# A change to a kernel

A Trainium2 kernel in raw Bass. Each change is traced through the code before it is run; then its result is given, and at the end why.

## The inputs

From the reference program:

~~~python
kernel_name = 'mk_gnn_resnorm_d2_gnn_r16_10d177'
~~~

The reference program's inputs, by name, type and shape:

~~~text
x: float32 [6250, 128]
src: int32 [206250]
dst: int32 [206250]
edge_type_4: int32 [206250]
edge_weight: float32 [206250]
L0_gnn_W1: float32 [4, 128, 128]
L0_gnn_b1: float32 [128]
L0_gnn_W2: float32 [4, 128, 128]
L0_gnn_b2: float32 [128]
L0_gnn_W3: float32 [4, 128, 128]
L0_gnn_b3: float32 [128]
L1_gnn_W: float32 [128, 128]
L1_gnn_att_src: float32 [2, 64]
L1_gnn_att_dst: float32 [2, 64]
L1_gnn_bias: float32 [128]
~~~

## The kernel

This version passes the check below. Parts that the changes do not touch are left out, as marked.

~~~python
from contextlib import ExitStack
import concourse.bass as bass
from concourse import mybir
F32, BF16 = mybir.dt.float32, mybir.dt.bfloat16
I32, U32, U16 = mybir.dt.int32, mybir.dt.uint32, mybir.dt.uint16
ALU = mybir.AluOpType
ACT = mybir.ActivationFunctionType
AX = mybir.AxisListType
P = 128
N_NODES, D, N_EDGES, N_TYPES, HEADS = 6250, 128, 206250, 4, 2
HC = D // HEADS
NB = -(-N_NODES // P)
# ... lines 13 to 15 left out
COLS = -(-N_EDGES // P)
# ... lines 17 to 24 left out
EDGES_PAD = P * COLS
BIG = 2.0 ** 100
NO_NODE = -1.0
class Plan:
    def __init__(self, tiles, part, ring):
        self.tiles, self.part, self.ring = tiles, part, ring
        per = tiles * P
        most = (N_EDGES + NB * (per - 1)) // per
        self.steps = -(-most // part)
        self.groups = self.steps * part
        self.step_tiles = tiles * part
        self.slots = self.groups * tiles
        self.shift = per.bit_length() - 1
GAT = Plan(tiles=4, part=1, ring=8)
# ... lines 39 to 44 left out
class Turns:
    def __init__(self, steps, ring):
        self.steps, self.ring = steps, ring
SORT = Turns(COLS // SPAN, 4)
CH = 4
CCOLS = COLS // CH
CSPANS = SORT.steps // CH
TURN = SPAN
RING_TURNS = 3
RING = RING_TURNS * TURN
RB = 117
# ... lines 56 to 61 stand in the diff
DONE_FROM = (3 * CSTEPS + CCOLS) // GP
BATCHES = [range(0, 1)] + [range(n + 1, n + 1 + GP) for n in range(0, NB - 1, GP)]
NBATCH = len(BATCHES)
ROLL = 8
GAT_GROUPS = EDGES_PAD // (GAT.tiles * P)
AHEAD = BW - 2
# ... lines 68 to 70 left out
assert CCOLS == CSPANS * TURN and CSTEPS >= CCOLS + BW + 1 and GRP.steps % 3 == 0
assert GP * (DONE_FROM + 1) == 3 * CSTEPS + CCOLS + 1 and DONE_FROM + NBATCH < GRP.steps and NB % GP == 1
class Step:
    def __init__(self, plan, base, i=None):
        self.plan, self.base, self.i = plan, base, i
    def live(self, lag):
        return self.i is not None or 0 <= self.base + lag < self.plan.steps
    def slot(self, lag):
        return (self.base + lag) % self.plan.ring
    def at(self, lag, times=1, plus=0):
        c = (self.base + lag) * times + plus
        return c if self.i is None else self.i * (self.plan.ring * times) + c
    def landed(self, lag, earlier=0, dmas=1):
        c = 16 * dmas * ((self.base + lag) // self.plan.ring + 1 + earlier)
        return c if self.i is None else self.i * (16 * dmas) + c
def run_steps(eng, plan, behind, ahead, body, last=0):
    whole = (plan.steps - ahead - behind - last) // plan.ring
    start, end = behind, behind + whole * plan.ring
    for q in range(-ahead, start):
        body(Step(plan, q))
    with eng.Fori(0, whole) as i:
        for j in range(plan.ring):
            body(Step(plan, start + j, i))
    for q in range(end, plan.steps + behind):
        body(Step(plan, q))
def wait_apart(eng, sem, value, count):
    eng.wait_ge(sem, value)
    eng.sem_inc(count, 1)
class Chain:
    def __init__(self, eng, sem):
        self.eng, self.sem, self.n = eng, sem, 0
# ... lines 102 to 109 left out
def gnn_kernel(nc, x, src, dst, etype, weight, w1, b1, w2, b2, w3, b3, w_gat, att_src, att_dst,
               bias_gat, out):
    ctx = ExitStack()
    with ctx:
        def sb(name, shape, dt=F32, scope=ctx):
            return scope.enter_context(nc.sbuf_tensor(name, shape, dt))
        def sem(name):
            return ctx.enter_context(nc.semaphore(name))
        gcn_slots = nc.dram_tensor("gcn_slots", [SLOT_TILES * P, PARTS], BF16).ap()
        counted = nc.dram_tensor("counted", [P, 1], F32).ap()
        by_dst = [nc.dram_tensor(f"by_dst_{n}", [EDGES_PAD + GAT.tiles * P, 1], dt).ap()
# ... lines 121 to 129 left out
        before = sb("before", [P, P])
        ones = sb("ones", [P, P])
        zeros = sb("zeros", [P, NBINS], BF16)
        w_all = sb("w_all", [P, 3, N_TYPES * D])
        w_att = sb("w_att", [P, D])
# ... lines 135 to 137 left out
        pad_row = sb("pad_row", [1, ROW])
        att_tmp = sb("att_tmp", [P, 2, D])
        bias = sb("bias", [P, 4, D])
        att = sb("att", [P, 2, D])
# ... lines 142 to 148 stand in the diff
        gat_base = sb("gat_base", [P, GAT.groups])
        xs = sb("xs", [P, NB, D])
        nodeT = sb("nodeT", [P, GP, P])
        node = nodeT[:, 2:GP, :]
        rows = sb("rows", [P, 4, N_TYPES * D])
        tile_col = sb("tile_col", [RB, CH * 4])
        iota_n = sb("iota_n", [P, CSTEPS])
        sort = ExitStack()
        src_i = sb("src_i", [P, COLS], I32, sort)
# ... lines 158 to 163 left out
        dst_next = sb("dst_next", [P, 1], I32, sort)
        pads = [sb(f"pads{n}", [P, GAT.tiles], dt, sort) for n, dt in (("src", I32), ("dst", F32))]
# ... lines 166 to 175 left out
        most = sb("most", [BW, 1], F32, sort)
# ... lines 177 to 184 left out
        ended = sb("ended", [NB, CH, CSTEPS], F32, sort)
# ... lines 186 to 215 left out
        place = sb("place", [P, COLS], F32, tail)
        others = sb("others", [P, 2, P], F32, tail)
        below = sb("below", [P, P], F32, tail)
        base = sb("base", [P, 2], F32, tail)
        at_stage = sb("at_stage", [P, SPAN], U32, tail)
        rec_stage = sb("rec_stage", [P, SPAN, PARTS], BF16, tail)
        pair_stage = [sb(f"pair_stage{n}", [P, SPAN], dt, tail)
                      for n, dt in (("src", I32), ("dst", F32))]
        tail.close()
        sort.close()
        loaded = ExitStack()
        sel = sb("sel", [RB, CH * 4, CCOLS], F32, loaded)
        loaded.close()
        acc_all = sb("acc", [P, NB + GP - 1, GAT_W])
        acc = acc_all[:, 0:NB, :]
        loaded = ExitStack()
        tiles = sb("tiles", [RB, CH * 4, P * PARTS], BF16, loaded)
        field = sb("field", [RB, 2, 3, 4 * P], F32, loaded)
        part_u = sb("part_u", [RB, 3, 4 * P], U16, loaded)
        loaded.close()
        z = sb("z", [P, NB, D])
        part_0 = sb("part_0", [RB, P], U16)
        stats = sb("stats", [P, NB, 6])
        mv = sb("mv", [P, NB, 2])
# ... lines 240 to 255 stand in the diff
        a_lo = sb("a_lo", [P, R, T])
        a_roll = sb("a_roll", [P, ROLL, T, ROW])
        a_rows = sb("a_rows", [P, R, T, ROW])
        a_miss = sb("a_miss", [P, 4, T, P], BF16)
# ... lines 260 to 273 left out
        wide = ctx.enter_context(nc.psum_tensor("wide", [P, 2, HEADS, T, P], F32))
        bank += [wide[:, k // 2, k % 2, :, :].rearrange("p t e -> p (t e)") for k in range(4)]
        s_const, s_fill, s_chain = sem("s_const"), sem("s_fill"), sem("s_chain")
# ... lines 277 to 289 left out
        s_idx, s_rec = sem("s_idx"), sem("s_rec")
        s_idx0, s_flip0, s_field0, s_quarter = sem("s_idx0"), sem("s_flip0"), sem("s_field0"), sem("s_quarter")
        s_tiled, s_starts = sem("s_tiled"), sem("s_starts")
        s_gen, s_gend, s_gst, s_gsc = (sem(n) for n in ("s_gen", "s_gend", "s_gst", "s_gsc"))
# ... lines 294 to 300 stand in the diff
        s_tm = sem("s_tm")
        s_tr = sem("s_tr")
        s_tw = [sem(f"s_tw{k}") for k in range(4)]
        s_ln, s_ln2 = sem("s_ln"), sem("s_ln2")
# ... lines 305 to 310 left out
        sa = {n: sem(f"sa_{n}") for n in ("lo", "miss", "cand", "T", "hotT", "scale", "node", "p", "msg",
                                          "pv", "add", "max", "m1", "m2", "m3", "m4", "m5", "e1", "e2",
                                          "e3", "pair")}
        s_ag = [sem(f"s_ag{k}") for k in range(R)]
        s_src = sem("s_src")
# ... lines 316 to 322 stand in the diff
            return bank[2 - j % 2][:, 256:256 + GAT.tiles * 2 * HEADS]
        def pv_ps(j):
            return bank[1 + j % 2][:, 0:HEADS * (HC + 1)]
        acc_v = acc[:, :, 0:HEADS * (HC + 1)].rearrange("p b (h c) -> p b h c", h=HEADS)
        def sums_of(j):
            return bank[(2, 3, 5)[j % 3]]
        def spread(ap, shape):
            return ap.to_broadcast(shape)
# ... lines 331 to 335 left out
        def turns(layer, n):
            return NB + (layer - 1) * NBATCH + n
        def plane_bank(c, n):
            return bank[(3 * c + n) % 8]
        def of_block(q, lag):
            return q.i is not None or 0 <= q.base + lag < NB
        block = ctx.enter_context(nc.Block())
# ... lines 343 to 345 left out
        def _(sp):
# ... lines 347 to 405 left out
            groups = by_dst[0][0:EDGES_PAD, 0].rearrange("(n g p t) -> n p g t", n=CSPANS, p=P, t=GAT.tiles)
            planes = src_plane[:, :].rearrange("p (n g t) -> p n g t", n=CSPANS, t=GAT.tiles)
            for n in range(CSPANS):
                sp.dma_start(planes[:, n, :, :], groups[n]).then_inc(s_src, 16)
# ... lines 410 to 417 left out
            def body(q):
                if q.live(2):
                    group = sp.value_load(gat_at[0:1, bass.ds(q.at(2), 1), 0], min_val=0, max_val=GAT_GROUPS - 1)
                    if q.live(2 - R):
                        wait_apart(sp, sa["cand"], q.at(2 - R, 1, 1), s_apart)
                    sp.dma_start(e_dst[:, q.slot(2), :].unsqueeze(1), dst_groups[:, bass.ds(group, 1), :]
                                 ).then_inc(s_el[q.slot(2)], 16)
                if q.live(0):
                    tile = sp.value_load(gat_at[0:1, bass.ds(q.at(0), 1), 0], min_val=0, max_val=GAT_GROUPS - 1)
                    slot = sp.value_load(gat_at[0:1, bass.ds(q.at(0), 1), 1], min_val=0, max_val=ROLL - 1)
                    if q.live(-R):
                        wait_apart(sp, sa["msg"], q.at(-R, 1, 1), s_apart)
                    wait_apart(sp, s_land, tile + (3 * CH * CCOLS + 1), s_apart)
                    sp.dma_start(a_rows[:, q.slot(0), :, :].rearrange("p t k -> p (t k)").unsqueeze(1),
                                 a_roll[:, bass.ds(slot, 1), :, :].rearrange("p g t k -> p g (t k)")
                                 ).then_inc(s_ag[q.slot(0)], 16)
# ... lines 434 to 444 left out
        def _(pool):
# ... lines 446 to 449 left out
            nc.gpsimd.memset(ones[:, :], 1.0).then_inc(s_const, 1)
            pool.wait_ge(s_const, 1)
            nc.gpsimd.affine_select(out=ident[:, :], in_=ones[:, :], compare_op=ALU.is_equal, fill=0.0,
                                    base=0, pattern=[[1, P]], channel_multiplier=-1)
            nc.gpsimd.affine_select(out=before[:, :], in_=ones[:, :], compare_op=ALU.is_gt, fill=0.0,
                                    base=0, pattern=[[1, P]], channel_multiplier=-1).then_inc(s_const, 1)
# ... lines 456 to 464 left out
            def body(q):
                if not q.live(0):
                    return
                k = q.slot(0)
                wait_apart(pool, s_run, q.at(0, 1, 1), s_apart)
                wait_apart(pool, s_at2, q.at(0, 1, 1), s_apart)
                if q.live(-1):
                    wait_apart(pool, s_wrote, q.at(-1, 16, 16), s_apart)
                pool.indirect_dma_start(
                    out=gcn_slots, out_offset=bass.IndirectOffsetOnAxis(ap=at_u[:, k:k + 1], axis=0),
                    in_=run[:, k, :], in_offset=None).then_inc(s_wrote, 16)
            pool.wait_ge(s_pads, 96)
            run_steps(pool, SORT, 1, 0, body)
            def place_all(first_op, key, cols, starts_at):
# ... lines 479 to 482 left out
                def done(ins, i=None):
# ... lines 484 to 487 left out
                    wait_apart(pool, s_gen, count if i is None else i * loop_ops + count, s_apart)
# ... lines 489 to 492 left out
                with pool.Fori(0, BW) as i:
# ... lines 494 to 506 left out
                    wait_apart(pool, s_gend, i * 32 + (16 + s_gend_from[0]), s_apart)
                    pool.dma_start(others[:, 0, :], counted.rearrange("p o -> (p o)").partition_broadcast(P)
                                   ).then_inc(s_gend, 16)
                    wait_apart(pool, s_gend, i * 32 + (32 + s_gend_from[0]), s_apart)
# ... lines 511 to 529 left out
            pool.wait_ge(s_wrote, 16 * SORT.steps)
# ... lines 531 to 533 left out
            with pool.Else():
                s_gend_from = [0]
                pool.wait_ge(s_starts, 1)
                nc.gpsimd.affine_select(out=below[:, :], in_=ones[:, :], compare_op=ALU.is_gt, fill=0.0,
                                        base=0, pattern=[[-1, P]], channel_multiplier=1).then_inc(s_gen, 1)
# ... lines 539 to 548 left out
                with pool.Fori(0, COLS // SPAN) as i:
                    at = bass.ds(i * SPAN, SPAN)
                    nc.gpsimd.tensor_copy(at_stage[:, :], place[:, at]).then_inc(s_gst, 1)
# ... lines 552 to 554 left out
                    wait_apart(pool, s_gst, i * (PARTS + 1) + (PARTS + 1), s_apart)
# ... lines 556 to 559 left out
                    wait_apart(pool, s_gsc, i * (16 * SPAN) + (64 + 16 * SPAN), s_apart)
                place_all(ops, dst_hi[:, :, 0], slice(0, COLS), None)
                with pool.Fori(0, COLS // SPAN) as i:
                    at = bass.ds(i * SPAN, SPAN)
                    nc.gpsimd.tensor_copy(at_stage[:, :], place[:, at]).then_inc(s_gst, 1)
                    for n, tile in enumerate((src_i, dst_f)):
                        nc.gpsimd.tensor_copy(pair_stage[n][:, :], tile[:, at]).then_inc(s_gst, 1)
                    wait_apart(pool, s_gst, i * 3 + ((PARTS + 1) * SORT.steps + 3), s_apart)
                    for n in range(2):
                        for c in range(SPAN):
                            pool.indirect_dma_start(
                                out=by_dst[n], out_offset=bass.IndirectOffsetOnAxis(
# ... lines 572 to 574 left out
                    wait_apart(pool, s_wrote, i * (32 * SPAN) + (16 * SORT.steps + 32 * SPAN), s_apart)
                pool.sem_inc(s_paired, 1)
            def pass_landed(layer, n):
                q, u = divmod(n, len(FOURS))
                tiles_n = len(FOURS[u])
                pool.wait_ge(s_g[u], 16 * tiles_n * (SORT.steps * layer + q + 1))
                pool.sem_inc(s_land, tiles_n)
            for layer in range(3):
# ... lines 583 to 589 stand in the diff
                        pool.wait_ge(s_idx0, 1)
                    if (q == 1 or c and u == 0) and not layer:
                        pool.wait_ge(s_idx, c + 1)
                    for low, high in SUBS:
                        steps = CSTEPS * c + u * TURN + high + 1 - RING + AHEAD
                        if u < RING_TURNS:
# ... lines 596 to 602 stand in the diff
                            pool.indirect_dma_start(
                                out=g_rows[:, tile % RING, :], out_offset=None, in_=gcn_tables[layer % 2],
                                in_offset=bass.IndirectOffsetOnAxis(ap=at, axis=0),
                            ).then_inc(s_g[t // 4], 16)
# ... lines 607 to 609 left out
                pass_landed(layer, SORT.steps * len(FOURS) - 1)
# ... lines 611 to 615 left out
            def rolled(g):
                return 3 * 16 * SORT.steps * len(FOURS[g % ROLL]) + 16 * T * (g // ROLL + 1)
            for g in range(GAT_GROUPS):
                if g >= ROLL:
                    need = pool.value_load(gat_need[0:1, g - ROLL:g - ROLL + 1], min_val=1, max_val=GAT.steps)
                    wait_apart(pool, sa["cand"], need, s_apart)
# ... lines 622 to 627 left out
                if g:
                    wait_apart(pool, s_g[(g - 1) % ROLL], rolled(g - 1), s_land)
            wait_apart(pool, s_g[(GAT_GROUPS - 1) % ROLL], rolled(GAT_GROUPS - 1), s_land)
        @block.scalar
        def _(act):
# ... lines 633 to 635 left out
            nc.scalar.copy(dst_hi[:, :, :], spread(tmp_f[:, :].bitcast(I32).unsqueeze(2), two)).then_inc(s_wide, 1)
            act.wait_ge(s_key, 2)
            nc.scalar.copy(src_hi[:, :, :], spread(src_lo[:, :].unsqueeze(2), two)).then_inc(s_wide, 1)
# ... lines 639 to 652 left out
            def span_body(q):
# ... lines 654 to 656 left out
                if of_block(q, -2):
                    b = q.at(-2)
                    act.wait_ge(s_tm, q.at(-2, 1, 1))
                    if of_block(q, -6):
                        act.wait_ge(s_tw[q.slot(-2)], q.landed(-6))
                    nc.scalar.activation(rows[:, q.slot(-2), :], bank[5][:, :], ACT.Copy,
                                         scale=inv_deg[:, bass.ds(b, 1)]).then_inc(s_tr, 1)
# ... lines 664 to 689 left out
                if of_block(q, -1):
                    act.wait_ge(s_tT, q.at(-1, 1, 1))
                    nc.scalar.copy(nodeT[:, q.slot(-1) % 2, :], bank[6][:, P:2 * P]).then_inc(s_tc, 1)
                if of_block(q, 0):
                    nc.scalar.copy(node[:, q.slot(0) % 2, :].unsqueeze(1), xs[:, bass.ds(q.at(0), 1), :]
                                   ).then_inc(s_node, 1)
            run_steps(act, SORT, 6, 3, span_body)
            for c in range(CH):
                steps = slice(c * CSTEPS, (c + 1) * CSTEPS)
                for n, plane in ((1, rec_lo), (2, rec_w)):
                    act.wait_ge(s_flip, 3 * c + n + 1)
                    nc.scalar.copy(plane[:, steps], plane_bank(c, n)[:, 0:CSTEPS]).then_inc(s_rec, 1)
# ... lines 702 to 704 left out
                cs = slice(blocks.start, blocks.stop)
                act.wait_ge(s_ln, n + 1)
                nc.scalar.sqrt(mv[:, cs, 1], mv[:, cs, 1]).then_inc(s_ln2, 1)
            def gat_rows(n):
# ... lines 709 to 768 stand in the diff
                    nc.scalar.activation(a_hotT[:, q.slot(2) % 2, :, :], wide[:, q.slot(2) % 2, 0, :, :],
                                         ACT.Identity, bias=1.0, scale=1.0 / BIG).then_inc(sa["hotT"], 1)
                if q.live(4):
                    j, w = q.slot(4), q.slot(4) % 2
                    act.wait_ge(sa["miss"], q.at(4, 1, 1))
                    nc.scalar.activation(a_hot[:, j, :, :], a_miss[:, j % 4, :, :], ACT.Identity,
                                         bias=1.0, scale=-1.0)
                    if q.live(2):
                        act.wait_ge(sa["T"], q.at(2, 1, 1))
                    act.wait_ge(s_ag[j], q.landed(4))
                    for t in range(T):
                        for h in range(HEADS):
                            last = nc.scalar.activation(
                                a_cand[:, w, h, t, :], a_miss[:, j % 4, t, :], ACT.Identity, scale=-BIG,
                                bias=a_rows[:, j, t, ROW - HEADS + h:ROW - HEADS + h + 1])
                    last.then_inc(sa["cand"], 1)
                if q.live(2):
                    act.wait_ge(sa["m4"], q.at(2, 1, 1))
                    nc.scalar.activation(a_scale[:, q.slot(2), :], a_drop[:, q.slot(2), :], ACT.Exp
                                         ).then_inc(sa["scale"], 1)
                if q.live(0):
                    act.wait_ge(sa["e3"], q.at(0, 1, 1))
                    if q.live(-1):
                        act.wait_ge(sa["msg"], q.at(-1, 1, 1))
                    nc.scalar.activation(p_ps[:, q.slot(0), :, :], a_l[:, q.slot(0), :, :], ACT.Exp
                                         ).then_inc(sa["p"], 1)
# ... lines 795 to 802 left out
            for c in range(len(CHUNKS) + 1):
                if c < len(CHUNKS):
                    ln_sqrt(NBATCH + c, CHUNKS[c])
                if c >= 1:
                    act.wait_ge(s_den, 1 + c)
                    for b in range((c - 1) * C, min(c * C, NB - DVE_LAST)):
                        last = nc.scalar.activation(xs[:, b, :], xs[:, b, :], ACT.Identity,
                                                    scale=mv[:, b, 1:2], bias=mv[:, b, 0:1])
                    last.then_inc(s_fin, 1)
        @block.tensor
        def _(pe):
# ... lines 814 to 823 left out
)
# ... lines 825 to 840 left out
            def start_groups():
                pe.wait_ge(s_plan, 2)
                nc.tensor.matmul(bank[0][0:NB, 500:501], bins[0:1, 7, 0:NB], ones[0:1, 0:1],
                                 start=True, stop=True).then_inc(s_planned, 1)
            def pass_groups():
                pe.wait_ge(s_plan, 3)
                nc.tensor.matmul(bank[0][:, 0:GAT.groups], ones[0:NB, :], passed[:, 0, :], start=True, stop=True)
                nc.tensor.matmul(bank[1][0:1, 0:GAT.groups], ones[0:NB, 0:1], passed[:, 1, :],
                                 start=True, stop=True).then_inc(s_planned, 1)
            def list_steps(numbers):
                for n in numbers:
                    c, k = divmod(n, 4)
                    last = nc.tensor.matmul(step_col[:, n:n + 1], ended[:, c, k * RB:(k + 1) * RB], ones[0:NB, 0:1],
                                            start=True, stop=True)
                return last
            def list_starts():
                nc.tensor.matmul(bank[2][:, 64:64 + CH * BW], ones[0:BW, :],
                                 start_diag[:, :, :].rearrange("p c b -> p (c b)"), start=True, stop=True
# ... lines 859 to 865 stand in the diff
            start_groups()
            start_blocks()
            pass_groups()
            pe.wait_ge(s_in["w"], 64)
# ... lines 870 to 872 left out
            def body(q):
                if q.live(3):
# ... lines 875 to 879 left out
                    for c in range(SPAN):
                        last = total(c, q.slot(3) % 2, q.slot(3))
# ... lines 882 to 928 left out
            pe.wait_ge(s_ranked, len(GROUPS) * SORT.steps)
# ... lines 930 to 938 left out
            pe.wait_ge(s_run, SORT.steps)
# ... lines 940 to 966 left out
            def sum_gcn(layer):
                ahead = []
                def turn(n):
# ... lines 970 to 985 left out
                def body(q):
                    if not q.live(0):
                        return
                    n = q.base - DONE_FROM if q.i is None else -1
                    if n == NBATCH and layer < 2:
                        products(n - 1)
                    add_up(q, ahead.pop() if n >= 1 else places_of(q))
                    if 0 <= n < NBATCH:
                        if n >= 1 and layer < 2:
                            products(n - 1)
                        ahead.append(places_of(Step(GRP, q.base + 1)))
                        if layer < 2:
                            turn(n)
                    if layer == 2 and n >= 1:
# ... lines 1000 to 1021 stand in the diff
            pe.wait_ge(s_rec, 2 * CH)
            for layer in range(3):
                sum_gcn(layer)
            def body(q):
                if q.live(3):
                    j, w = q.slot(3), q.slot(3) % 2
                    pe.wait_ge(sa["cand"], q.at(3, 1, 1))
                    if q.live(1):
                        pe.wait_ge(sa["hotT"], q.at(1, 1, 1))
                    for h in range(HEADS):
                        for t in range(T):
                            last = nc.tensor.transpose(wide[:, w, h, t, :], a_cand[:, w, h, t, :],
                                                       ident[:, :])
                    last.then_inc(sa["T"], 1)
                if q.live(-1):
                    pe.wait_ge(sa["msg"], q.at(-1, 1, 1))
                    if q.live(-3):
                        pe.wait_ge(sa["add"], q.at(-3, 1, 2))
                    j = q.slot(-1)
                    for t in range(T):
                        last = nc.tensor.matmul(pv_ps(j), a_hot[:, j, t, :],
                                                a_msg[:, j % 2, t, :], start=(t == 0), stop=(t == T - 1))
                    last.then_inc(sa["pv"], 1)
                if q.live(2):
                    j = q.slot(2)
                    pe.wait_ge(sa["pair"], q.at(2, 1, 1))
                    pe.wait_ge(sa["hotT"], q.at(2, 1, 1))
                    for t in range(T):
                        last = nc.tensor.matmul(node_ps(j)[:, t * 4:(t + 1) * 4], a_hotT[:, j % 2, t, :],
                                                a_pair[:, j, :], start=True, stop=True)
                    last.then_inc(sa["node"], 1)
            run_steps(pe, GAT, 2, 5, body)
        @block.vector
        def _(dve):
# ... lines 1056 to 1063 left out
            V.memset(pads[1][:, :], float(PAD_NODE)).then_inc(s_fill, 1)
# ... lines 1065 to 1093 left out
            V.tensor_scalar(src_lo[:, :], src_i[:, :], 7, None, ALU.logical_shift_right).then_inc(s_key, 1)
# ... lines 1095 to 1169 left out
            V.memset(most[:, :], 0.0).then_inc(s_at, 1)
            def body(q):
                k3, w3, w1, w0 = q.slot(3), q.slot(3) % 2, q.slot(1) % 2, q.slot(0) % 2
                def weigh(h):
# ... lines 1174 to 1176 left out
                    return V.tensor_tensor(
                        v_hot[:, h, 0:n, :, :].rearrange("p c v (k j) -> p c v k j", j=2),
                        spread(hot[:, q.slot(0), cs, :].rearrange("p c (k j) -> p c k j", j=2).unsqueeze(2), shape),
                        spread(val2[:, w0, cs, :, :].unsqueeze(3), shape), ALU.mult).then_inc(s_pv, 1)
# ... lines 1181 to 1239 left out
                if q.live(3):
# ... lines 1241 to 1243 left out
                    V.tensor_tensor(starts[:, w3, :], upto[:, w3, :], ps, ALU.subtract).then_inc(s_first, 1)
# ... lines 1245 to 1248 left out
                    V.scalar_tensor_tensor(at_f[:, k4:k4 + 1], at_f[:, k3:k3 + 1], upto[:, w3, SPAN - 1:],
                                           jump[:, bass.ds(q.at(3), 1)], ALU.add, ALU.add).then_inc(s_at, 1)
                    V.tensor_tensor(most[:, :], most[:, :], upto[:, w3, SPAN - 1:], ALU.max).then_inc(s_at, 1)
# ... lines 1252 to 1269 left out
            dve.wait_ge(s_at, 2 * SORT.steps + 1)
# ... lines 1271 to 1310 left out
            def decode(c):
                code = tiles[:, 4 * c:4 * c + 4, :].rearrange("p s (e k) -> p k (s e)", k=PARTS).bitcast(U16)
                idx, lo, w = (field[:, c % 2, n, :] for n in range(3))
# ... lines 1314 to 1318 left out
                V.tensor_scalar(idx[:, rest], code[:, 1, rest], float(MARK), 0.0, ALU.subtract, ALU.max)
                chain(V.tensor_scalar(part_u[:, 0, rest], code[:, 2, rest], 7, N_TYPES - 1,
                                      ALU.logical_shift_right, ALU.bitwise_and))
                chain(V.scalar_tensor_tensor(idx[:, rest], idx[:, rest], float(N_TYPES), part_u[:, 0, rest],
                                             ALU.mult, ALU.add))
# ... lines 1324 to 1327 left out
                V.tensor_copy(lo, part_u[:, 1, :])
# ... lines 1329 to 1331 left out
            def keep_idx(c):
                dve.wait_ge(s_flip, 3 * c + 1)
                skip = 0 if c else TURN
                V.tensor_copy(rec_idx[:, c * CCOLS + skip:(c + 1) * CCOLS], plane_bank(c, 0)[:, skip:CCOLS]
                              ).then_inc(s_idx, 1)
            dve.wait_ge(s_counted, 6)
# ... lines 1338 to 1361 stand in the diff
            for c in range(1, CH):
                list_tiles(c)
            chain(V.tensor_scalar(gat_block[:, :], gat_base[0:1, :], 1.0 / P, None, ALU.mult))
            chain(V.tensor_tensor(gat_group[:, :], iota_n[0:1, 0:GAT.groups], gat_block[:, :], ALU.subtract))
            chain(V.tensor_scalar(gat_group[:, :], gat_group[:, :], float(GAT_GROUPS - 1), None, ALU.min))
            chain(V.tensor_copy(gat_at[:, :, 0], gat_group[:, :]))
            chain(V.tensor_scalar(gat_at[:, :, 1], gat_at[:, :, 0], ROLL - 1, None, ALU.bitwise_and))
            dve.sem_inc(s_count, 1)
            for c in range(1, CH):
                choose(c)
# ... lines 1372 to 1374 left out
            chain(V.tensor_copy(iota_ps, iota[:, :]))
            def blocks_of(ap):
                _, values = nc.values_load_multi_w_load_instructions(
                    ap, engines=(mybir.EngineType.DVE,), min_val=0, max_val=NB - 1,
                    skip_runtime_bounds_check_because="a count of 1 to NB begun blocks, less one")
                return values
            def layer_gcn(layer):
                adds = ADDS * layer
                V.memset(acc_all[:, :, 0:D], 0.0).then_inc(s_gadd, 1)
                blocks = []
                def hot(q):
                    if q.live(2):
# ... lines 1387 to 1395 stand in the diff
                        hot(q)
                    if q.live(0):
                        j = q.slot(0)
                        if j % 3 == 0:
                            blocks[:] = blocks_of(gcn_at[0:1, bass.ds(q.at(0), 3), 0])
                        dve.wait_ge(s_gpe, q.at(0, 1, GRP.steps * layer + 1))
                        dst_ap = acc_all[:, bass.ds(blocks[j % 3], GP), 0:D]
                        dve.wait_ge(s_gadd, q.at(0, 1, adds + 1))
                        V.tensor_tensor(dst_ap, dst_ap, sums_of(j).rearrange("p (k d) -> p k d", k=GP), ALU.add
                                        ).then_inc(s_gadd, 1)
                        if layer == 2 and 1 <= n <= NBATCH:
                            masked(n - 1)
                        if 0 <= n < NBATCH:
                            dve.wait_ge(s_gadd, q.at(0, 1, adds + 2))
                            next_z(layer, slice(BATCHES[n].start, BATCHES[n].stop))
                            if layer < 2:
                                dve.wait_ge(s_tT, turns(layer + 1, n) + 1)
                                V.tensor_copy(*turned(n)).then_inc(s_tc, 1)
                                if n == NBATCH - 1:
                                    chain(V.scalar_tensor_tensor(xs[:, :, :], xs[:, :, :], 1.0 if layer else 5.0,
                                                                 z[:, :, :], ALU.mult, ALU.add))
                            else:
                                ln_stats(BATCHES[n], 16.0 * 1e-5)
                                hot(q)
                                third(n)
                run_steps(dve, GRP, 3, 2, body, NBATCH + 1)
                dve.wait_ge(s_gadd, adds + ADDS)
# ... lines 1423 to 1464 left out
            first = z[:, :, 0:HEADS]
            chain(V.tensor_tensor(first, state[:, :, 0, :], state[:, :, 1, :], ALU.add))
            chain(V.scalar_tensor_tensor(state[:, :, 2, :], first, 0.2, first, ALU.mult, ALU.max))
            dve.sem_inc(sa["add"], 1)
            def body(q):
# ... lines 1470 to 1483 left out
                if q.live(4):
                    dve.wait_ge(sa["lo"], q.at(4, 1, 1))
# ... lines 1486 to 1499 left out
                if q.live(0):
                    dve.wait_ge(sa["e1"], q.at(0, 1, 1))
                    V.scalar_tensor_tensor(a_l[:, e, :, :], a_z[:, e, :, :], 0.2, a_z[:, e, :, :],
                                           ALU.mult, ALU.max).then_inc(sa["e2"], 1)
                if q.live(4):
                    miss(1).then_inc(sa["miss"], 1)
                if q.live(2):
                    dve.wait_ge(sa["m2"], q.at(2, 1, 1))
                    V.scalar_tensor_tensor(a_top[:, m, :], a_sum[:, m, :], 0.2, a_sum[:, m, :],
                                           ALU.mult, ALU.max).then_inc(sa["m3"], 1)
# ... lines 1510 to 1513 left out
                if q.live(2):
                    dve.wait_ge(sa["m3"], q.at(2, 1, 1))
                    V.tensor_tensor(a_drop[:, m, :].unsqueeze(1), top, a_top[:, m, :].unsqueeze(1),
                                    ALU.subtract).then_inc(sa["m4"], 1)
                if q.live(-1):
                    dve.wait_ge(sa["p"], q.at(-1, 1, 1))
                    V.scalar_tensor_tensor(
# ... lines 1521 to 1523 left out
                        ALU.min, ALU.mult).then_inc(sa["msg"], 1)
# ... lines 1525 to 1539 left out
                if q.live(-2):
                    dve.wait_ge(sa["scale"], q.at(-2, 1, 1))
# ... lines 1542 to 1552 left out
                if q.live(5):
                    l = q.slot(5)
                    dve.wait_ge(s_el[l], q.landed(5))
                    V.tensor_scalar(a_lo[:, l, :], e_dst[:, l, :],
                                    gat_base[:, bass.ds(q.at(5), 1)], None, ALU.subtract).then_inc(sa["lo"], 1)
# ... lines 1558 to 1561 left out
            def divide(cs):
                for b in range(cs.start, cs.stop):
                    for h in range(HEADS):
                        half = xs[:, b, h * HC:(h + 1) * HC]
                        last = V.scalar_tensor_tensor(half, acc_v[:, b, h, 0:HC], z[:, b, h:h + 1], half,
# ... lines 1567 to 1569 left out
            dve.wait_ge(sa["add"], GAT.steps + 1)
            quotients(slice(NB - C, NB))
            for c in range(1, len(CHUNKS) + 1):
# ... lines 1573 to 1582 left out
                dve.wait_ge(s_ln2, NBATCH + c)
# ... lines 1584 to 1593 left out
def kernel(**inputs):
# ... lines 1595 to 1600 left out
    for name in _INS:
        a = _np.ascontiguousarray(inputs[name])
        arrays[f"in_{name}"] = a
        args.append(nc.dram_tensor(f"in_{name}", a.shape, _mybir.dt.from_np(a.dtype),
# ... lines 1605 to 1609 left out
~~~

## The check

Each version is built for the chip and then run in the instruction-level simulator with its race detector on. The run must end, and the outputs must be finite and agree with the reference within bounds. A version can fail by a data race, a semaphore race, a deadlock, NaN or inf, wrong values, a read of memory that it has not written, or a refusal by the build. The simulator fills memory that was never written with NaN and refuses most reads of bytes that still belong to an earlier tile.

## Change 1, to the kernel above

~~~diff
--- before.py
+++ after.py
@@ -56,6 +56,7 @@
 CSTEPS = 4 * RB
 SLOT_TILES = CH * CSTEPS
 GP = 4
+SLOT_SHIFT = (GP * D).bit_length() - 1
 ALL_GROUPS = SLOT_TILES // GP
 GRP = Turns(ALL_GROUPS - 3, 9)
 ADDS = GRP.steps + 1
@@ -142,7 +143,7 @@
         inv_deg = sb("inv_deg", [P, NB])
         deg_mask = sb("deg_mask", [P, NB])
         falls_i = sb("falls_i", [1, 1], I32)
-        gcn_at = sb("gcn_at", [65, ALL_GROUPS, GP + 1], I32)
+        gcn_at = sb("gcn_at", [33, ALL_GROUPS, GP + 1], I32)
         gat_block = sb("gat_block", [1, GAT.groups], I32)
         gat_at = sb("gat_at", [1, GAT.groups, 2], I32)
         gat_need = sb("gat_need", [1, GAT_GROUPS], I32)
@@ -240,16 +241,15 @@
         src_plane = sb("src_plane", [P, GAT_GROUPS * GAT.tiles], I32)
         gcn_scope = ExitStack()
         rec_idx = sb("rec_idx", [P, CH * CCOLS], U32, gcn_scope)
-        rec_lo = sb("rec_lo", [P, SLOT_TILES], BF16, gcn_scope)
+        rec_lo = sb("rec_lo", [P, SLOT_TILES], F32, gcn_scope)
         rec_w = sb("rec_w", [P, SLOT_TILES], F32, gcn_scope)
         g_rows = sb("g_rows", [P, RING, D], F32, gcn_scope)
+        listing = ExitStack()
+        row_no = sb("row_no", [33, CSTEPS], F32, listing)
+        row_i = sb("row_i", [33, CSTEPS], I32, listing)
+        place_no = sb("place_no", [33, 2, CSTEPS], F32, listing)
+        listing.close()
         g_hot = sb("g_hot", [P, 3, GP, P], F32, gcn_scope)
-        listing = ExitStack()
-        row_no = sb("row_no", [65, CSTEPS], F32, listing)
-        row_i = sb("row_i", [65, CSTEPS], I32, listing)
-        gat_group = sb("gat_group", [1, GAT.groups], F32, listing)
-        listing.close()
-        g_step = sb("g_step", [P, 3, GP, D], F32, gcn_scope)
         gcn_scope.close()
         T, R = GAT.tiles, GAT.ring
         e_dst = sb("e_dst", [P, R, T])
@@ -294,7 +294,7 @@
         s_hot, s_cnt = sem("s_hot"), sem("s_cnt")
         s_sqrt = sem("s_sqrt")
         s_g = [sem(f"s_g{k}") for k in range(len(FOURS))]
-        s_land, s_copied, s_ghot, s_gpe, s_gadd = (sem(n) for n in ("s_land", "s_copied", "s_ghot", "s_gpe", "s_gadd"))
+        s_land, s_ghot, s_gpe, s_gadd = (sem(n) for n in ("s_land", "s_ghot", "s_gpe", "s_gadd"))
         s_z = [sem(f"s_z{l}") for l in range(4)]
         s_tT = sem("s_tT")
         s_tc = sem("s_tc")
@@ -316,7 +316,7 @@
         s_apart = sem("s_apart")
         s_fin, s_last, s_out = sem("s_fin"), sem("s_last"), sem("s_out")
         step_col = bank[2][0:RB, 0:CH * 4]
-        begun_blocks = wide[0:65, :, :, :, :].rearrange("p a h t e -> p (a h) (t e)")[:, :, 0:CSTEPS]
+        begun_blocks = wide[0:33, :, :, :, :].rearrange("p a h t e -> p (a h) (t e)")[:, :, 0:CSTEPS]
         iota_ps = bank[0][:, 0:P]
         p_ps = bank[3][:, 0:GAT.ring * GAT.tiles * HEADS].rearrange("p (r t h) -> p r t h", r=GAT.ring, t=GAT.tiles)
         def node_ps(j):
@@ -583,7 +583,7 @@
                 for k in range(4):
                     pool.wait_ge(s_tw[k], 16 * (layer + 1) * len(range(k, NB, 4)))
                 if layer:
-                    pool.wait_ge(s_copied, layer * GRP.steps)
+                    pool.wait_ge(s_gpe, layer * GRP.steps)
                 for q in range(SORT.steps):
                     c, u = divmod(q, CSPANS)
                     if q == 0 and not layer:
@@ -596,7 +596,7 @@
                             last = u * TURN + high - RING == -1
                             steps = CSTEPS * c if last else steps - CSTEPS + CCOLS
                         if q >= RING_TURNS:
-                            wait_apart(pool, s_copied, layer * GRP.steps - (-steps // GP), s_apart)
+                            wait_apart(pool, s_gpe, layer * GRP.steps - (-steps // GP), s_apart)
                         for t in range(low, high + 1):
                             tile = TURN * q + t
                             at = rec_idx[:, tile:tile + 1] if q else first_idx[:, t:t + 1]
@@ -709,60 +709,29 @@
                 for b in BATCHES[n]:
                     act.wait_ge(s_tm, 3 * NB + b + 1)
                     nc.scalar.copy(acc[:, b, :], product_bank(b)[:, 0:GAT_W]).then_inc(s_tr, 1)
-            def scale_rows(layer):
-                ahead = []
+            def end_layer(layer):
                 def rows_of(n):
                     for b in BATCHES[n]:
                         act.wait_ge(s_tm, (layer + 1) * NB + b + 1)
                         act.wait_ge(s_tw[b % 4], 16 * (tw_before(layer + 1, b % 4) + b // 4))
                         nc.scalar.activation(rows[:, b % 4, :], product_bank(b), ACT.Copy,
                                              scale=inv_deg[:, b:b + 1]).then_inc(s_tr, 1)
-                def body(q):
-                    if not q.live(0):
-                        return
-                    n = q.base - DONE_FROM if q.i is None else -1
-                    if n <= 0:
-                        scale(q, slots_of(q))
-                    if 0 <= n < NBATCH:
-                        following = Step(GRP, q.base + 1)
-                        scale(following, ahead.pop() if n else slots_of(following))
-                        if n + 1 < NBATCH:
-                            ahead.append(slots_of(Step(GRP, q.base + 2)))
+                for n in range(NBATCH + 1):
                     if n >= 1 and layer < 2:
                         rows_of(n - 1)
                     if n >= 1 and layer == 2:
                         act.wait_ge(s_tT, turns(3, n - 1) + 1)
                         nc.scalar.copy(*turned(n - 1)).then_inc(s_tc, 1)
                         gat_rows(n - 1)
-                    if 0 <= n < NBATCH and layer == 2:
+                    if n < NBATCH and layer == 2:
                         ln_sqrt(n, BATCHES[n])
                         act.wait_ge(s_third, n + 1)
                         for b in BATCHES[n]:
                             last = nc.scalar.activation(xs[:, b, :], xs[:, b, :], ACT.Identity,
                                                         scale=mv[:, b, 1:2], bias=mv[:, b, 0:1])
                         last.then_inc(s_added, 1)
-                def slots_of(q):
-                    tile = act.value_load(gcn_at[32:33, bass.ds(q.at(0), 1), GP], min_val=0,
-                                          max_val=CH * CCOLS - 1)
-                    _, values = nc.values_load_multi_w_load_instructions(
-                        gcn_at[32:33, bass.ds(q.at(0), 1), 0:GP].rearrange("p g k -> p (g k)"),
-                        engines=(mybir.EngineType.Activation,), min_val=0, max_val=RING - 1,
-                        skip_runtime_bounds_check_because="a tile modulo the ring")
-                    return *values, tile
-                def scale(q, values):
-                    j = q.slot(0) % 3
-                    *slots, tile = values
-                    if q.live(-3) or layer:
-                        act.wait_ge(s_gpe, q.at(-3, 1, GRP.steps * layer + 1))
-                    act.wait_ge(s_land, tile + (CH * CCOLS * layer + 1))
-                    for k in range(GP):
-                        last = nc.scalar.activation(g_step[:, j, k, :].unsqueeze(1),
-                                                    g_rows[:, bass.ds(slots[k], 1), :],
-                                                    ACT.Copy, scale=rec_w[:, bass.ds(q.at(0, GP, k), 1)])
-                    last.then_inc(s_copied, 1)
-                run_steps(act, GRP, 3, 0, body, NBATCH + 1)
             for layer in range(3):
-                scale_rows(layer)
+                end_layer(layer)
             def body(q):
                 if q.live(2):
                     act.wait_ge(sa["max"], q.at(2, 1, 1))
@@ -859,7 +828,7 @@
                                  ).then_inc(s_counted, 1)
             def list_begun():
                 for c in range(CH):
-                    last = nc.tensor.matmul(begun_blocks[:, c, :], ones[0:NB, 0:65], ended[:, c, :],
+                    last = nc.tensor.matmul(begun_blocks[:, c, :], ones[0:NB, 0:33], ended[:, c, :],
                                             start=True, stop=True)
                 last.then_inc(s_counted, 1)
             count_sources()
@@ -1000,22 +969,27 @@
                         turn(n - 1)
                         products(n - 1)
                 def places_of(q):
-                    _, places = nc.values_load_multi_w_load_instructions(
-                        gcn_at[64:65, bass.ds(q.at(0), 1), 0:GP].rearrange("p g k -> p (g k)"),
-                        engines=(mybir.EngineType.PE,), min_val=0, max_val=(GP - 1) * D,
-                        skip_runtime_bounds_check_because="a block less its group's first, at most one per step")
-                    return places
-                def add_up(q, places):
+                    tile = pe.value_load(gcn_at[32:33, bass.ds(q.at(0), 1), GP], min_val=0,
+                                         max_val=CH * CCOLS - 1)
+                    _, values = nc.values_load_multi_w_load_instructions(
+                        gcn_at[32:33, bass.ds(q.at(0), 1), 0:GP].rearrange("p g k -> p (g k)"),
+                        engines=(mybir.EngineType.PE,), min_val=0, max_val=(RING - 1) * GP * D,
+                        skip_runtime_bounds_check_because="a slot of the ring, and a block less its group's first")
+                    return *values, tile
+                def add_up(q, values):
                     j = q.slot(0)
+                    *values, tile = values
                     if q.live(-3) or layer:
                         pe.wait_ge(s_gadd, q.at(-3, 1, ADDS * layer + 2))
                     nc.tensor.matmul(sums_of(j)[:, :], zeros[0:1, 0:1].to_broadcast([1, P]),
                                      zeros[0:1, 0:1].to_broadcast([1, GP * D]), start=True, stop=False)
                     pe.wait_ge(s_ghot, q.at(0, 1, GRP.steps * layer + 1))
-                    pe.wait_ge(s_copied, q.at(0, 1, GRP.steps * layer + 1))
+                    pe.wait_ge(s_land, tile + (CH * CCOLS * layer + 1))
                     for k in range(GP):
-                        last = nc.tensor.matmul(sums_of(j)[:, bass.ds(places[k], D)], g_hot[:, j % 3, k, :],
-                                                g_step[:, j % 3, k, :], start=False, stop=(k == GP - 1))
+                        slot, place = values[k] >> SLOT_SHIFT, values[k] & (GP - 1) * D
+                        last = nc.tensor.matmul(sums_of(j)[:, bass.ds(place, D)], g_hot[:, j % 3, k, :],
+                                                g_rows[:, bass.ds(slot, 1), :].rearrange("p g d -> p (g d)"),
+                                                start=False, stop=(k == GP - 1))
                     last.then_inc(s_gpe, 1)
                 run_steps(pe, GRP, 3, 0, body, NBATCH + 1)
             pe.wait_ge(s_idx, CH)
@@ -1338,30 +1312,32 @@
             decode(0)
             first_begun = begun_blocks.rearrange("p c (g k) -> p c g k", k=GP)
             firsts_of = gcn_at[0:1, :, 0].rearrange("p (c g) -> p c g", c=CH)
-            places_of = gcn_at[64:65, :, :].rearrange("p (c g) k -> p c g k", c=CH)
             groups_of = gcn_at[32:33, :, :].rearrange("p (c g) k -> p c g k", c=CH)
+            def by_group(row):
+                return row.rearrange("p (g k) -> p g k", k=GP)
             def list_tiles(c):
-                chain(V.scalar_tensor_tensor(row_no[0:33, :], iota_n[0:33, :], float(c * CCOLS + 1),
-                                             begun_blocks[0:33, c, :], ALU.add, ALU.subtract))
+                row, turn = row_no[32:33, :], row_i[32:33, :]
+                at, off = place_no[32:33, 0, :], place_no[32:33, 1, :]
+                chain(V.scalar_tensor_tensor(row, iota_n[32:33, :], float(c * CCOLS + 1),
+                                             begun_blocks[32:33, c, :], ALU.add, ALU.subtract))
                 chain(V.tensor_scalar(firsts_of[:, c, :], first_begun[0:1, c, :, 0], -1.0, None, ALU.add))
-                chain(V.tensor_scalar(row_no[64:65, :], begun_blocks[64:65, c, :], float(D), None, ALU.mult))
-                at_row = row_no[64:65, :].rearrange("p (g k) -> p g k", k=GP)
-                chain(V.tensor_tensor(places_of[:, c, :, 0:GP], at_row,
-                                      spread(at_row[:, :, 0:1], [1, CSTEPS // GP, GP]), ALU.subtract))
+                chain(V.tensor_scalar(at, begun_blocks[32:33, c, :], float(D), None, ALU.mult))
+                chain(V.tensor_tensor(by_group(off), by_group(at),
+                                      spread(by_group(at)[:, :, 0:1], [1, CSTEPS // GP, GP]), ALU.subtract))
                 dve.sem_inc(s_count, 1)
-                chain(V.tensor_scalar(row_no[0:33, :], row_no[0:33, :], float(c * CCOLS + CCOLS - 1), None, ALU.min))
-                chain(V.tensor_scalar(row_i[0:33, :], row_no[0:33, :], 705.0, None, ALU.mult))
-                tile_row = row_no[32:33, :].rearrange("p (g k) -> p g k", k=GP)
-                turn_row = row_i[32:33, :].rearrange("p (g k) -> p g k", k=GP)
-                V.tensor_copy(groups_of[:, c, :, GP], tile_row[:, :, GP - 1])
-                chain(V.tensor_scalar(row_i[0:33, :], row_i[0:33, :], 16, None, ALU.logical_shift_right))
-                chain(V.scalar_tensor_tensor(groups_of[:, c, :, 0:GP], turn_row, -float(RING), tile_row,
+                chain(V.tensor_scalar(row, row, float(c * CCOLS + CCOLS - 1), None, ALU.min))
+                chain(V.tensor_scalar(turn, row, 705.0, None, ALU.mult))
+                V.tensor_copy(groups_of[:, c, :, GP], by_group(row)[:, :, GP - 1])
+                chain(V.tensor_scalar(turn, turn, 16, None, ALU.logical_shift_right))
+                chain(V.scalar_tensor_tensor(at, turn, -float(RING), row, ALU.mult, ALU.add))
+                chain(V.scalar_tensor_tensor(groups_of[:, c, :, 0:GP], by_group(at), float(GP * D), by_group(off),
                                              ALU.mult, ALU.add))
             list_tiles(0)
             keep_idx(0)
             for c in range(1, CH):
                 list_tiles(c)
             chain(V.tensor_scalar(gat_block[:, :], gat_base[0:1, :], 1.0 / P, None, ALU.mult))
+            gat_group = row_no[0:1, 0:GAT.groups]
             chain(V.tensor_tensor(gat_group[:, :], iota_n[0:1, 0:GAT.groups], gat_block[:, :], ALU.subtract))
             chain(V.tensor_scalar(gat_group[:, :], gat_group[:, :], float(GAT_GROUPS - 1), None, ALU.min))
             chain(V.tensor_copy(gat_at[:, :, 0], gat_group[:, :]))
@@ -1387,9 +1363,11 @@
                         j = q.slot(2) % 3
                         if q.live(-1) or layer:
                             dve.wait_ge(s_gpe, q.at(-1, 1, GRP.steps * layer + 1))
-                        lo = rec_lo[:, bass.ds(q.at(2, GP), GP)]
-                        V.tensor_tensor(g_hot[:, j, :, :], spread(iota_ps.unsqueeze(1), [P, GP, P]),
-                                        spread(lo.unsqueeze(2), [P, GP, P]), ALU.is_equal).then_inc(s_ghot, 1)
+                        for k in range(GP):
+                            step = bass.ds(q.at(2, GP, k), 1)
+                            last = V.tensor_scalar(g_hot[:, j, k, :], iota_ps, rec_lo[:, step], rec_w[:, step],
+                                                   ALU.is_equal, ALU.mult)
+                        last.then_inc(s_ghot, 1)
                 def body(q):
                     n = q.base - DONE_FROM if q.i is None else -1
                     if layer < 2 or not 0 <= n < NBATCH:
~~~

### Trace

**Step 1. Hunks in order.**
- `SLOT_SHIFT` is new, from `GP * D`.
- `gcn_at` shrinks to 33 partitions.
- `rec_lo` becomes F32. `g_step` goes. `row_no`, `row_i` and new `place_no` take the bytes of `g_hot`.
- `s_copied` goes.
- `begun_blocks` covers 33 partitions of `wide`.
- Pool's ring waits move to `s_gpe`.
- ScalarE loses `scale`, keeping a plain loop over n.
- `list_begun` uses 33 columns of `ones`.
- TensorE loads packed values and the tile from row 32, waits on `s_land` and reads `g_rows` directly.
- `list_tiles` packs slot and place. `gat_group` becomes a slice of `row_no`.
- `hot` makes four weighted `tensor_scalar` results per group.

**Step 2. Constants.** COLS = ceil(206250/128) = 1612, so CCOLS = 403. The factor 705/65536 is about 1/93, so RING = 93 and SPAN = 31. CSTEPS = 468, ALL_GROUPS = 468, GRP.steps = 465. DONE_FROM = (1404+403)//4 = 451 and NBATCH = 13. SLOT_SHIFT = 512.bit_length()-1 = 9.

**Step 3. Does packing survive unpacking?** `at` is the slot, 0 to 92. `off` is (begun minus the group's first begun) times 128. At most one block begins per step, so it is 0, 128, 256 or 384. The packed value is slot*512 + off, at most 92*512+384 = 47488, exact in fp32. `values[k] >> 9` returns the slot. Python binds `*` before `&`, so the mask is 384, which keeps exactly the two place bits. First trip, slot 0 and off 0, gives 0 and 0. A middle value, slot 40 and off 256, is 20736: shift 40, mask 256. The last, 47488, gives 92 and 384. The place slice ends at 384+128 = 512, inside the bank.

**Step 4. Is `max_val=(RING - 1) * GP * D` too small?** It is 47104, while 47488 can occur. The load skips its runtime bounds check, and 47104 >> 9 is still 92, inside the ring. The stated bound is loose on the low side, but no address computed from it changes. How the builder ranges `&` is not printed.

**Step 5. `list_tiles` order.** `row`, `firsts_of` and `at` read `begun_blocks` before `dve.sem_inc(s_count, 1)`, so the PSUM reads are done at that signal. `off` reads `at` after a chain. `turn` comes from `row`, is shifted, then `at` is overwritten with `turn * -93 + row`; `off` was already computed. Division check: 92*705 = 64860 gives 0, 93*705 = 65565 gives 1, 1580 gives 16, 1581 gives 17. The unchained `tensor_copy` of column GP reads `row` and writes `gcn_at`; the next chained operation follows it on a strict FIFO engine, so the wait for that operation's increment covers the copy too. All operands sit at partition 32, so the two SBUF inputs start in one quadrant.

**Step 6. Does TensorE read row 32 too early?** The packed row is finished after the `s_count` increment, so that signal would no longer be enough. TensorE also has `pe.wait_ge(s_idx, CH)` before the layers. `keep_idx` increments `s_idx` once per chunk. Only `keep_idx(0)` stands before `list_tiles(1)` to `list_tiles(3)`; the other three can only follow the printed listing and `choose` calls. A count of four therefore covers every `list_tiles`. That wait closes it.

**Step 7. Overlay of the listing.** `row_no` 1872, `row_i` 1872 and `place_no` 3744 make 7488 bytes, against 6144 for `g_hot`. Without padding, they overlie `g_hot` and 1344 bytes past it. VectorE alone writes and reads the listing and later writes `g_hot` itself. `gat_group` needs GAT.groups = (206250+49*511)//512 = 451 columns, within 468. Space: `rec_lo` adds 3744 and `g_step` frees 6144. Old end was `g_rows` plus 12288, new end is, without padding, `rec_lo`'s 3744 plus 7488, so the peak drops. The early `tiles`/`field` scope lies under `z`, `src_plane` and at most `rec_idx`, whose addresses stay. Where the sort scope's tensors lie is left out.

**Step 8. `hot` operands.** Both pointer scalars, `rec_lo` and `rec_w`, are now F32 and so share a dtype, as the Trainium skill's page "DVE: scalar operands, raw-bit mode, write accounting and state across instructions" requires of two in one instruction. The input is `iota_ps` in PSUM, the sole tensor input, and output is SBUF F32. (iota == lo) * w times the raw row equals the old product. Four instructions run in order and the last increments `s_ghot`, keeping one per group.

**Step 9. Is `rec_w` ready for VectorE?** VectorE's own `s_rec` wait is left out. Chunk 3 starts at group 351, and `hot` for it waits on `s_gpe`, which TensorE raises only after `pe.wait_ge(s_rec, 2 * CH)`. For early groups, the plane of chunk 2's weight is in bank (6+2)%8 = 0, which `iota_ps` overwrites; the overwrite needs six `s_rec` increments, covering chunks 0 to 2. The exact constant is unseen, but nothing printed contradicts it.

**Step 10. Ring of `g_hot`.** Hot for group q+2 waits `s_gpe` ≥ q + 465*layer, so group q-1, the previous user of that third, is done. At q = -2 of layer 1 the wait is 463, which covers group 462, slot 0. Good across the layer seam.

**Step 11. Ring of `g_rows`.** Pool now waits on `s_gpe`, raised by the last of four matmuls; the Trainium skill's "TensorE: Matmul & The Clock Gate" says matmuls complete in program order. Counts match `s_copied`: one per group, 465 per layer. Reads wait for `s_land ≥ tile + 1612*layer + 1`, tile being the group's last and largest. Pool raises `s_land` only after `s_g`, so the rows have landed.

**Step 12. Can Pool and TensorE block each other?** Group completion needs its tiles, `s_ghot` and `s_gadd` of group q-3. None needs a later gather that waits for this group. The old copy waited for the same tiles, and its third-previous `s_gpe`. In the tail, TensorE's turns and products lean on VectorE, ScalarE and table writes for the other table, not on later gathers of this layer. No cycle appears.

**Step 13. ScalarE's plain loop.** n runs 0 to 13, as q = 451 to 464 did. `rows_of` keeps its `s_tm` and `s_tw` waits. `gat_rows` writes `acc` of batch n-1: batch 0 is block 0, and group 452 starts at step 404 with at least block 1; batch 1 ends at block 4, and group 453 starts at block 5 or later. The turn it follows depends on `next_z`. Ordered.

**Step 14. GAT buffers over `g_rows` and `rec_w`.** ScalarE's first GAT writes wait on `sa["miss"]` from VectorE, which has passed `s_gadd` ≥ adds+ADDS. The last GAT table rows come after TensorE's add_up(464). Pool's exact wait before its rolled gathers is left out.

**Step 15. Look-ahead values.** At n = 0 `places_of(q)` is loaded; n = 12 queues base 464, popped at n = 13. Five values each, unpacked as `*values, tile`. The dynamic `g_rows` slice is [P, 1, D], flattened to [P, 128] F32, legal as moving operand.

**Step 16. Weighing.** No printed fault is met. The riskiest access is TensorE's direct read of `g_rows` against Pool's next gather; `wait_apart(pool, s_gpe, ...)` together with the `s_land` wait closes it. Remaining doubts are the short `max_val`, register use on TensorE and unseen sort-scope addresses. The forecast is a pass.

Verdict before the run: it passes the check (chance of passing: 77 in 100).

### Result

The version passed the check.

## Why change 1 passed

A near version failed with a data race:

~~~text
RaceCondition: Single-core race (core 0)
WRITE(place_no) without proper synchronization with prior op WRITE(tiles) that updates s_tile1 to 16, but this WRITE only waited on s_tile1 >= 0. The prior op is SDMA packets on HWDGE queue of SP (qSPDynamicHW) engines 0,1,2,3,4,5,6,7,8,9,10,11,12 (#84 on engine 0).
Prior Instruction I-194 :  SP DMACopy wait:S[s_tile0]>=16 out=[dt.bfloat16@tiles_set+2048:[[8192, 117], [512, 4], [1, 512]]] in=[dt.bfloat16@gcn_slots_set+239616:[[512, 117], [59904, 4], [1, 512]]] queue=qSPDynamicHW mode=Copy oob_is_err=True cce_op=AluOpType.bypass single_packet=False ant_dge_precooked=True  update:S[s_tile1]+=16
[cut]
~~~

From that version to this one:

~~~diff
--- before.py
+++ after.py
@@ -235,10 +235,4 @@
         part_u = sb("part_u", [RB, 3, 4 * P], U16, loaded)
         loaded.close()
-        listing = ExitStack()
-        row_no = sb("row_no", [33, CSTEPS], F32, listing)
-        row_i = sb("row_i", [33, CSTEPS], I32, listing)
-        place_no = sb("place_no", [33, 2, CSTEPS], F32, listing)
-        gat_group = sb("gat_group", [1, GAT.groups], F32, listing)
-        listing.close()
         z = sb("z", [P, NB, D])
         part_0 = sb("part_0", [RB, P], U16)
@@ -251,4 +245,9 @@
         rec_w = sb("rec_w", [P, SLOT_TILES], F32, gcn_scope)
         g_rows = sb("g_rows", [P, RING, D], F32, gcn_scope)
+        listing = ExitStack()
+        row_no = sb("row_no", [33, CSTEPS], F32, listing)
+        row_i = sb("row_i", [33, CSTEPS], I32, listing)
+        place_no = sb("place_no", [33, 2, CSTEPS], F32, listing)
+        listing.close()
         g_hot = sb("g_hot", [P, 3, GP, P], F32, gcn_scope)
         gcn_scope.close()
@@ -1339,4 +1338,5 @@
                 list_tiles(c)
             chain(V.tensor_scalar(gat_block[:, :], gat_base[0:1, :], 1.0 / P, None, ALU.mult))
+            gat_group = row_no[0:1, 0:GAT.groups]
             chain(V.tensor_tensor(gat_group[:, :], iota_n[0:1, 0:GAT.groups], gat_block[:, :], ALU.subtract))
             chain(V.tensor_scalar(gat_group[:, :], gat_group[:, :], float(GAT_GROUPS - 1), None, ALU.min))
~~~

The easiest break is where the listing scratch lies. `list_tiles(0)` runs before any printed wait for the later tile loads. The near version opened `listing` right after `loaded.close()`, so it shared bytes with `tiles`. Counted from the start of `tiles`, with no padding, `row_no` takes 0 to 1872, `row_i` 1872 to 3744 and `place_no` 3744 to 7488.

The message's DMA writes `tiles_set+2048` in bf16, which is bytes 4096 to 8192 on 117 partitions. That overlaps `place_no` at partition 32. It updates `s_tile1`, and the write of `place_no` had waited only for `s_tile1 >= 0`. The deciding rule comes from the message: an SP DMA's write and VectorE's later write to the same bytes need a wait between them.

Here `listing` opens after `g_rows`. `tiles`, `field` and `part_u` end at 16384 + 12288 + 3072 = 31744. `z`, `part_0`, `stats`, `mv` and `src_plane` already take 25088 + 256 + 1176 + 392 + 6448 = 33360, so the scratch lies well past every tile load. It now shares bytes with `g_hot`, which VectorE itself writes later. The kernel before the change also kept `listing` behind `g_rows` and `g_hot`, which protected it.

On a chip. No chip run of this version is shown, and a pass in the simulator leaves that open.

The trace in hindsight. The forecast was right. Step 7 decided it: it put the listing over `g_hot` and the tile scope under `z` and `src_plane`. It gave no byte count for that scope (31744 against 33360) and did not name the tile DMA as the danger. Step 16 ranked the `g_rows` ring first instead.

Step 5 is false in "All operands sit at partition 32": `firsts_of` is row 0 of `gcn_at` and reads `first_begun[0:1, c, :, 0]`, so that instruction sits at partition 0. Its conclusion about two SBUF inputs stands.

Steps 6, 7, 9 and 14 rested partly on left-out lines: the later `keep_idx` calls, the sort scope, VectorE's `s_rec` wait and Pool's wait. The pass settles those doubts, and the short `max_val`, for the check only.

To carry over. When scratch moves into bytes shared with a closed scope, add up the offsets and see whether a DMA into that scope can still be in flight. A wait on one chunk's load semaphore does not cover the next chunk's bytes.
